# A change to a kernel

A Trainium2 kernel in raw Bass for eight cores. Each change is traced through the code before it is run; then its result is given, and at the end why.

## The inputs

The reference program's inputs, by name, type and shape, before any split over the cores:

~~~text
L0_attn_hidden_states: float32 [8, 512, 128]
L0_attn_Wq: float32 [128, 128]
L0_attn_bq: float32 [128]
L0_attn_Wk: float32 [128, 128]
L0_attn_bk: float32 [128]
L0_attn_Wv: float32 [128, 128]
L0_attn_bv: float32 [128]
L0_attn_Wo: float32 [128, 128]
L0_attn_bo: float32 [128]
L0_attn_dist_emb: float32 [73, 8]
L0_ffn_Win: float32 [128, 64]
L0_ffn_bin_: float32 [64]
L0_ffn_W1: float32 [64, 16]
L0_ffn_b1: float32 [64, 16]
L0_ffn_W2: float32 [64, 16]
L0_ffn_b2: float32 [64]
L0_ffn_Wout: float32 [64, 128]
L0_ffn_bout: float32 [128]
~~~

## The kernel

This version passes the check below. Parts that the changes do not touch are left out, as marked.

~~~python
from contextlib import ExitStack
import numpy as np
import concourse.bass as bass
from concourse import mybir
from concourse.bass_utils import run_bass_kernel_spmd
F32 = mybir.dt.float32
F16 = mybir.dt.float16
ALU = mybir.AluOpType
ACT = mybir.ActivationFunctionType
AX_X = mybir.AxisListType.X
NCORES = 8
L, H = 512, 128
NH, D = 16, 8
LEFT, RIGHT = 64, 8
NPOS = LEFT + RIGHT + 1
M, INNER = 64, 16
P = 128
LT = L // P
LN_EPS = 1e-5
SCALE = float(D) ** -0.5
VW = 16
GQ = 16
NPAIR = L // GQ
HG = NH // 2
CH = 64
NCH = L // CH
GC = CH // GQ
BQ = 32
NEXP = NCH * LT
UNITS = [(2 * lt + n, rt) for lt, halves in enumerate((((1, 3, 2, 0), (0, 1, 3, 2)), ((3, 0, 1, 2), (1, 2, 0, 3)),
                                                        ((0, 1, 2, 3), (2, 3, 1, 0)), ((2, 3, 0, 1), (2, 3, 0, 1))))
         for n, rts in enumerate(halves) for rt in rts]
UNIT_AT = {u: i for i, u in enumerate(UNITS)}
VALUES = [sorted((max(UNIT_AT[2 * lt, rt], UNIT_AT[2 * lt + 1, rt]), rt) for rt in range(LT)) for lt in range(LT)]
EARLY = 2
SPREAD = [0, 2, 1, 3, 4, 5, 6, 7]
J = 4
NBLK = L // J
CB = CH // J
PARTS = 4
MROW = 3 * 2 * D
RBEG = GQ + RIGHT
RTILE = P
KR, KL = 0, L - RBEG
KW = KL + L
KT0 = RTILE - RBEG
TW = KW - KT0
TL = L - RTILE
TA = TL + P
YOFF = P + LEFT - J
YL = YOFF + P
YROFF = -J
YR = P + J
YLEN = YL + YR
E_WQ, E_WK, E_ID, E_COL = 0, H, 2 * H, 3 * H
COL_BQ, COL_BK, COL_EL, COL_ER, COL_BIN, COL_B2, COL_BV = range(7)
NCOL = 7
E_M4 = E_COL + NCOL
E_M8 = E_M4 + J
E_TL, E_TR, E_LO, E_NLO = (E_M8 + HG + n for n in range(4))
E_END = E_M8 + HG + 4
L_WV, L_WO, L_WIN, L_WOUT = 0, H, 2 * H, 2 * H + M
L_ROW = L_WOUT + 2 * H
L_W1 = L_ROW + 2 * H
L_B1, L_W2 = L_W1 + INNER, L_W1 + 2 * INNER
L_END = L_W1 + 3 * INNER
Q_BANK, K_BANK = 0, 1
B0 = 3
O_BANK = 7
AHEAD = 7
VSTEP = AHEAD + LT + 1
BLOCKS, NORM, OUT = range(3)
def events():
    ev = []
    for lt in range(LT):
        done = VSTEP + 2 * LT * lt + LT
        ev += [(done - 1, BLOCKS, lt), (done, NORM, lt), (done + 1, OUT, lt)]
    return ev
EVENTS = events()
NSTEP = EVENTS[-1][0] + 1
def row_chunk(k):
    if k == NPAIR - 1:
        return NCH - 1
    return k // GC - 1 if k % GC == 0 and GC <= k < NPAIR else None
def ring_banks(k):
    return [Q_BANK, 2] + ([K_BANK] if k >= 2 else []) + ([O_BANK] if k <= VSTEP - 2 else [])
def ring_plan():
    order = [2, Q_BANK, O_BANK, K_BANK]
    user, plan = {}, {}
    for k in range(NPAIR):
        for who in [("max", 2 * k), ("max", 2 * k + 1)] + ([("row", row_chunk(k))] if row_chunk(k) is not None else []):
            bank = next(b for b in order if b in ring_banks(k))
            plan[who] = bank, user.get(bank)
            user[bank] = who
            order.remove(bank)
            order.append(bank)
    return plan, user
PLAN, _ = ring_plan()
def last_user(banks, before):
    return max(n for (what, n), (bank, _) in PLAN.items() if what == "max" and bank in banks and n < 2 * before)
def in_band(rt, first, n):
    lt = first // P
    if rt == lt:
        return True
    if rt < lt:
        return rt * P + P - 1 > first - LEFT
    return rt * P < first + n - 1 + RIGHT
def build(nc, x, early, late, toep_raw, out):
    q_d = [nc.dram_tensor(f"q_heads_{n}", [2, 4, 2, D, L], F16, kind="Internal").ap() for n in ("hi", "lo")]
    k_d = [nc.dram_tensor(f"keys_{n}", [2, 4, 2 * D, TW], F16, kind="Internal").ap() for n in ("hi", "lo")]
    with ExitStack() as ctx:
        def sb(name, shape, dt=F32):
            return ctx.enter_context(nc.sbuf_tensor(name, shape, dt))
        def pb(name, shape):
            return ctx.enter_context(nc.psum_tensor(name, shape, F32))
        def sem(name):
            return ctx.enter_context(nc.semaphore(name))
        base = sb("base", [P, LT, H])
        ew = sb("ew", [P, E_END])
        lw = sb("lw", [P, L_END])
# ... lines 121 to 145 left out
        qjh = sb("qjh", [P, J, NBLK], F16)
        qjl = sb("qjl", [P, J, NBLK], F16)
        ident16 = sb("ident16", [P, P], F16)
        sel = sb("sel", [P, 2, NH, PARTS, D], F16)
        bd = sb("bd", [P, NPAIR, GQ // J, HG, J], F16)
        kst = sb("kst", [P, 4, TW], F16)
        qbd = sb("qbd", [P, 4, 2, L], F16)
        vrow = sb("vrow", [P, LT, NH, VW])
        prob = sb("prob", [P, 2, LT, P // BQ, NH, BQ])
        oblk = sb("oblk", [P, LT * (P // 32), 32])
        rden = sb("rden", [P, NH])
        onorm = sb("onorm", [P, P // 32, LT, D])
        bvb = sb("bvb", [P, P])
        bvo = sb("bvo", [P, H])
        oT = sb("oT", [P, P])
        mcol = sb("mcol", [P, NCH, 2, 2, GC // 2], F16)
        mrow = sb("mrow", [GC, 2, 2 * P], F16)
        rows = sb("rows", [P, H])
        s_in = sb("s_in", [P, L // 2])
        relu = sb("relu", [P, INNER, L // 2])
        gT = sb("gT", [P, L // 2])
        ps = pb("ps", [P, 8, L])
        ps_b, ps_o = ps[:, B0:B0 + 4], ps[:, O_BANK]
        ident = ew[:, E_ID:E_ID + P]
        def col(n):
            return ew[:, E_COL + n:E_COL + n + 1]
        d_x0, d_x1, d_early, d_late, d_toep = sem("d_x0"), sem("d_x1"), sem("d_early"), sem("d_late"), sem("d_toep")
# ... lines 173 to 176 left out
        q_full, k_full, v_full, s_full, b_sel = sem("q_full"), sem("k_full"), sem("v_full"), sem("s_full"), sem("b_sel")
        c_qn, c_qnl, c_qjl, c_kh, c_kl, c_toep, c_toepl = (sem(n) for n in ("c_qn", "c_qnl", "c_qjl", "c_kh", "c_kl", "c_toep", "c_toepl"))
        c_sel, c_bqc, h_turn, c_id = sem("c_sel"), sem("c_bqc"), sem("h_turn"), sem("c_id")
        c_v, c_s, c_base, c_rows, c_m4 = sem("c_v"), sem("c_s"), sem("c_base"), sem("c_rows"), sem("c_m4")
        c_qj, c_bd, c_qbd0, c_kst0, c_po = sem("c_qj"), sem("c_bd"), sem("c_qbd0"), sem("c_kst0"), sem("c_po")
        c_bq0, c_bqp, c_bq1, c_bqh = sem("c_bq0"), sem("c_bqp"), sem("c_bq1"), sem("c_bqh")
        c_bd0, c_m8, c_eps = sem("c_bd0"), sem("c_m8"), sem("c_eps")
        b_hi = sem("b_hi")
        a_full, a_free, b_full, e_done = sem("a_full"), sem("a_free"), sem("b_full"), sem("e_done")
        p_done, s_rec, c_blk, c_norm, c_oT, c_bvb, bvo_full, c_bvo = (sem(n) for n in ("p_done", "s_rec", "c_blk", "c_norm", "c_oT", "c_bvb", "bvo_full", "c_bvo"))
        w_full, w_free, o_full, o_ev = sem("w_full"), sem("w_free"), sem("o_full"), sem("o_ev")
        c_idle = sem("c_idle")
        r_full, g_step, d_out = sem("r_full"), sem("g_step"), sem("d_out")
        d_m = [sem("d_m0"), sem("d_m1")]
        NQDMA = 12
        NG = 10
        RELU0 = 8
        def out_cols(i):
            return slice(2 * P, 3 * P) if i == 2 else slice(0, P)
        def out_bank(i):
            return ps_o if i < LT - 1 else ps_b[:, 2]
        def load_diagonal(eng, a, x):
            for g in range(2):
                for r in range(2):
                    row = 64 * g + 2 * D * a + D * r
                    eng.dma_start(qbd[row:row + D, :, r], q_d[x][g, :, r].rearrange("s d q -> d s q")).then_inc(d_qbd, 16)
        def load_keys(eng, a, x, k0, k1, landed):
            for g in range(2):
                row = 64 * g + 2 * D * a
                eng.dma_start(kst[row:row + 2 * D, :, k0:k1], k_d[x][g, :, :, k0:k1].rearrange("s r k -> r s k")).then_inc(landed, 16)
        def spread_heads(op, c):
            shape = [P, CB, HG, J]
            return op(bd[:, GC * c:GC * (c + 1)].rearrange("p u b h j -> p (u b) h j"),
                      qnh[:, CH * c:CH * (c + 1)].rearrange("p (b j) -> p b j", j=J).unsqueeze(2).broadcast_to(shape),
                      m8h[:].unsqueeze(1).unsqueeze(3).broadcast_to(shape), ALU.mult)
        def spread_blocks(op, to, frm, b0, b1):
            shape = [P, b1 - b0, NH, J]
            return op(to[:, b0:b1], frm.unsqueeze(3).broadcast_to(shape), m4h[:].unsqueeze(1).unsqueeze(1).broadcast_to(shape), ALU.mult)
        with nc.Block() as block:
            @block.sync
            def _(sp):
                for n, d_x in ((0, d_x0), (2, d_x1)):
                    sp.dma_start(base[:, n:n + 2], x[n * P:(n + 2) * P].rearrange("(t p) f -> p t f", p=P)).then_inc(d_x, 16)
                sp.wait_ge(d_x1, 16)
                sp.dma_start(traw[:], toep_raw).then_inc(d_toep, 16)
                sp.dma_start(lw[:], late).then_inc(d_late, 16)
                sp.wait_ge(c_qn, 1)
                sp.dma_start(q_d[0].rearrange("g s r d q -> (g s r d) q"), qnh[:]).then_inc(d_q[0], 16)
                sp.wait_ge(d_q[0], 16)
                sp.wait_ge(c_qbd0, 1)
                load_diagonal(sp, 0, 0)
                sp.wait_ge(c_qnl, 1)
                sp.dma_start(q_d[1].rearrange("g s r d q -> (g s r d) q"), qnl[:]).then_inc(d_q[1], 16)
                load_diagonal(sp, 1, 0)
                sp.wait_ge(d_k[1], 16)
                sp.wait_ge(c_kst0, 1)
                load_keys(sp, 1, 1, 0, TA, d_kst)
                sp.wait_ge(d_q[1], 16)
                load_diagonal(sp, 2, 1)
                for c in range(NCH):
                    if c == 1:
                        sp.wait_ge(d_k2[0], 16)
                        load_keys(sp, 0, 0, TA, TW, d_kst2)
                        load_keys(sp, 2, 0, TA, TW, d_kst2)
                        sp.wait_ge(d_k2[1], 16)
                        load_keys(sp, 1, 1, TA, TW, d_kst2)
                    sp.wait_ge(w_free, c + 1)
                    for u in range(2):
                        dst = bass.AP(qbd, MROW * 8 * L + CH * c + 2 * GQ * u, [[64 * 8 * L, 2], [L, HG], [1, 2 * GQ]])
                        src = bass.AP(mrow, (u * 2 + c % 2) * 2 * P, [[2 * 4 * P, 2], [2 * GQ, HG], [1, 2 * GQ]])
                        sp.dma_start(dst, src).then_inc(d_m[c % 2], 16)
                for n in range(LT):
                    sp.wait_ge(o_ev, max(n, 2) + 1)
                    sp.dma_start(out[n * P:(n + 1) * P], base[:, n]).then_inc(d_out, 16)
                sp.wait_ge(d_out, 16 * LT)
            @block.gpsimd
            def _(pool):
                ones = float(np.array([0x3C003C00], np.uint32).view(np.float32)[0])
                nc.gpsimd.memset(kst[:].rearrange("p s k -> p (s k)").bitcast(F32), ones).then_inc(c_kst0, 1)
                nc.gpsimd.memset(sel[:].rearrange("p x h a d -> p (x h a d)").bitcast(F32), 0.0).then_inc(c_sel, 1)
                nc.gpsimd.memset(qbd[:].rearrange("p s r q -> p (s r q)").bitcast(F32), 0.0).then_inc(c_qbd0, 1)
                pool.wait_ge(d_early, 16)
                nc.gpsimd.tensor_copy(m4h[:], ew[:, E_M4:E_M4 + J]).then_inc(c_m4, 1)
                nc.gpsimd.tensor_copy(m8h[:], ew[:, E_M8:E_M8 + HG]).then_inc(c_m8, 1)
                nc.gpsimd.tensor_copy(ident16[:], ident).then_inc(c_id, 1)
                pool.wait_ge(c_sel, 1)
                for x, a in ((0, 0), (0, 1), (1, 2)):
                    nc.gpsimd.tensor_copy(sel[:, x, :, a], ident.rearrange("p (h d) -> p h d", d=D)).then_inc(c_sel, 1)
                nc.gpsimd.tensor_copy(bvb[:], col(COL_BV).broadcast_to([P, P])).then_inc(c_bvb, 1)
                pool.wait_ge(d_late, 16)
                nc.gpsimd.tensor_tensor(rows[:], lw[:, L_ROW:L_ROW + H], lw[:, L_ROW + H:L_ROW + 2 * H], ALU.add).then_inc(c_rows, 1)
                pool.wait_ge(c_m4, 1)
                pool.wait_ge(c_m8, 1)
                pool.wait_ge(c_qn, 1)
                pool.wait_ge(c_bd0, 1)
                spread_heads(nc.gpsimd.tensor_tensor, 1).then_inc(c_bd, 1)
                pool.wait_ge(c_bqh, 1)
                for b0, b1 in ((4, 8), (8, 16), (16, 24), (24, 32)):
                    spread_blocks(nc.gpsimd.tensor_tensor, bq1, bqh[:, :, b0:b1].rearrange("p h b -> p b h"), b0, b1).then_inc(c_bq1, 1)
                for n in (2, 3):
                    spread_heads(nc.gpsimd.tensor_tensor, n).then_inc(c_bd, 1)
                pool.wait_ge(c_bqc, 4)
                for n in SPREAD:
                    if n == NCH - 1:
                        pool.wait_ge(c_xn, LT)
                        pool.wait_ge(c_rows, 1)
                        pool.wait_ge(c_bvo, 1)
                        nc.gpsimd.tensor_tensor(rows[:], rows[:], bvo[:], ALU.add).then_inc(c_rows, 1)
                        pool.wait_ge(c_rows, 2)
                        nc.gpsimd.tensor_tensor(base[:], base[:], rows[:].unsqueeze(1).broadcast_to([P, LT, H]), ALU.add).then_inc(c_base, 1)
                    if n > 3:
                        spread_heads(nc.gpsimd.tensor_tensor, n).then_inc(c_bd, 1)
                    for b in (CB * n, CB * n + 8):
                        spread_blocks(nc.gpsimd.tensor_tensor, bq3, bqc[:, :, b:b + 8].rearrange("p h b -> p b h"), b, b + 8).then_inc(c_bqp, 1)
                w2 = lw[:, L_W2:L_W2 + INNER].unsqueeze(2).broadcast_to([P, INNER, L // 2])
                n = 0
                for first in (0, INNER // 2):
                    pool.wait_ge(r_full, first + INNER // 2)
                    half = relu[:, first:first + INNER // 2]
                    nc.gpsimd.tensor_tensor(half, half, w2[:, first:first + INNER // 2], ALU.mult).then_inc(g_step, 1)
                    n += 1
                    for m in (4, 2, 1):
                        pool.wait_ge(g_step, n)
                        nc.gpsimd.tensor_tensor(half[:, 0:m], half[:, 0:m], half[:, m:2 * m], ALU.add).then_inc(g_step, 1)
                        n += 1
                    if first == 0:
                        pool.wait_ge(g_step, n)
                        nc.gpsimd.tensor_scalar(relu[:, 0], relu[:, 0], 1.0, col(COL_B2), ALU.mult, ALU.add).then_inc(g_step, 1)
                        n += 1
                pool.wait_ge(g_step, n)
                nc.gpsimd.tensor_tensor(gT[:], relu[:, 0], relu[:, INNER // 2], ALU.add).then_inc(g_step, 1)
            @block.tensor
            def _(pe):
                def wait_bank(before):
                    if before:
                        what, n = before
                        pe.wait_ge(a_free if what == "max" else w_free, n + 1)
                def max_order(p):
                    return [(s, PLAN["max", 2 * p + n][0]) for n, s in enumerate((1, 0))]
                def max_base(p):
                    order = max_order(p)
                    for n in range(2):
                        wait_bank(PLAN["max", 2 * p + n][1])
                    if p % GC == 0 and p > 0:
                        pe.wait_ge(c_bd, p // GC)
# ... lines 322 to 348 left out
                def near(i):
                    c, rt = UNITS[i]
                    return [q for q in range(CH * c, CH * c + CH, J) if in_band(rt, q, J)]
                def exp_banks(i):
                    return [ps_b[:, 2 * (i % 2) + n].rearrange("p (h q) -> p h q", q=BQ) for n in range(2)]
# ... lines 354 to 386 left out
                def exp_rel(i):
                    c, rt = UNITS[i]
                    lt, q0 = c * CH // P, CH * c
                    y0 = YL + P * rt + YROFF if rt > lt else P * rt + YOFF
                    for q in near(i):
                        n, at = (q - q0) // BQ, q % BQ
                        m = nc.tensor.matmul(exp_banks(i)[n][:, :, at:at + J], toep[:, y0 - q:y0 - q + P], bq3[:, q // J],
                                             start=False, stop=True, skip_group_check=True)
                        if q == near(i)[-1]:
                            m.then_inc(b_full, 1)
                def values(lt, n):
                    last, rt = VALUES[lt][n]
                    if n == 0:
                        if lt:
                            pe.wait_ge(o_ev, lt)
                        else:
                            pe.wait_ge(a_free, last_user((O_BANK,), NPAIR) + 1)
                    pe.wait_ge(e_done, last + 1)
                    for h in range(NH):
                        m = nc.tensor.matmul(ps_o[32 * (h % 4):32 * (h % 4) + VW, h // 4 * P:(h // 4 + 1) * P], vrow[:, rt, h],
                                             prob[:, lt % 2, rt, :, h], start=(n == 0 and h < 4), stop=(n == LT - 1),
                                             skip_group_check=True, tile_position=(0, 32 * (h % 4)))
                    m.then_inc(p_done, 1)
                def row(c):
                    bank, before = PLAN["row", c]
                    wait_bank(before)
                    pe.wait_ge(a_free, 2 * GC * (c + 1))
                    for n in range(2):
                        m = nc.tensor.matmul(ps[0:GC, bank, n * P:(n + 1) * P], mcol[:, c, n].rearrange("p s u -> p (s u)"), ident16[:],
                                             start=(n == 0), stop=True, skip_group_check=True)
                    m.then_inc(w_full, 1)
                def event(what, i):
                    to = out_bank(i)
                    def mlp(n):
                        o = L_WOUT + n // 2 * H
                        nc.tensor.matmul(to[:, out_cols(n) if n == LT - 1 else slice(n * P, (n + 1) * P)], gT[:, n % 2 * P:(n % 2 + 1) * P], lw[:, o:o + H],
                                         start=(n in (0, LT - 1)), stop=(n < 2), skip_group_check=True)
                    if what == NORM and i == LT - 1:
                        mlp(i)
                    if what == OUT:
                        if i == 2:
                            pe.wait_ge(g_step, NG)
                            pe.wait_ge(c_blk, i + 1)
                            for n in (0, 1, 2):
                                mlp(n)
                        pe.wait_ge(c_oT, i + 1)
                        nc.tensor.matmul(to[:, out_cols(i)], oT[:], lw[:, L_WO:L_WO + H], start=(i < 2), stop=True,
                                         skip_group_check=True).then_inc(o_full, 1)
                def keep_busy(n, bank, cols=L):
                    for _ in range(n):
                        nc.tensor.matmul(ps[:, bank, 0:cols], idle[:, 0:P], idle[:, 0:cols], start=True, stop=True)
                pe.wait_ge(c_idle, 1)
                keep_busy(10, 2)
                pe.wait_ge(d_x1, 16)
                keep_busy(9, 2)
                pe.wait_ge(d_early, 16)
                for n in range(LT):
                    pe.wait_ge(c_xn, n + 1)
                    nc.tensor.transpose(ps_b[:, n, 0:P], xn[:, n], ident).then_inc(t_full, 1)
                pe.wait_ge(c_xTa, 1)
                pe.wait_ge(c_xTd, 1)
# ... lines 448 to 453 left out
                m.then_inc(q_full, 1)
                nc.tensor.matmul(ps[:, K_BANK], ew[:, E_WK:E_WK + H], xT[:], start=True, stop=True).then_inc(k_full, 1)
                def select(x, heads):
                    for h in heads:
                        for j in range(J):
                            o = h % 4 * NBLK
                            m = nc.tensor.matmul(ps_b[32 * j:32 * j + 32, h // 4, o:o + NBLK],
                                                 sel[:, x, h].rearrange("p a d -> p (a d)"), (qjl if x else qjh)[:, j],
                                                 start=(x == 0 and h % 4 == 0), stop=True, skip_group_check=True, tile_position=(0, 32 * j))
                    return m
                pe.wait_ge(c_sel, 4)
                pe.wait_ge(c_qj, 1)
                select(0, range(NH)).then_inc(b_hi, 1)
                pe.wait_ge(d_late, 16)
                pe.wait_ge(c_po, 2)
# ... lines 469 to 477 left out
                for k in range(NSTEP):
# ... lines 479 to 484 left out
                        wait_bank(before)
                        keep_busy(2, bank)
                    i = k - AHEAD
                    if i == 0:
                        max_base(k)
                        max_rel(k)
                        pe.wait_ge(d_kst, 16 * 6)
                        pe.wait_ge(d_qbd, 16 * NQDMA)
                        pe.wait_ge(c_v, 1)
                        pe.wait_ge(c_bvo, 1)
                        pe.wait_ge(c_bqc, 4)
                    if i == 2 * LT:
                        pe.wait_ge(d_kst2, 16 * 6)
                    if 0 <= i < NEXP:
                        exp_scores(i, 0)
                    if k < NPAIR and i != 0:
                        max_base(k)
                    if 0 <= i < NEXP:
                        exp_scores(i, 1)
# ... lines 504 to 520 left out
                            m.then_inc(b_sel, 1)
                    if k in (3, 4):
                        if k == 3:
                            pe.wait_ge(c_bqc, 1)
                        for n in (2 * k - 6, 2 * k - 5):
                            m = nc.tensor.matmul(ps_b[:, 0, n * P:(n + 1) * P], xT[:, n * P:(n + 1) * P], lw[:, L_WV:L_WV + H],
                                                 start=(n == 0), stop=True, skip_group_check=True)
                        if k == 4:
                            m.then_inc(v_full, 1)
                            pe.wait_ge(c_bvb, 1)
                            pe.wait_ge(c_bqc, 4)
                            nc.tensor.matmul(ps_b[:, 3, 0:H], bvb[:], lw[:, L_WO:L_WO + H], start=True, stop=True).then_inc(bvo_full, 1)
                    for step, what, n in EVENTS:
                        if step == k:
                            event(what, n)
            @block.vector
            def _(dve):
                def row(c):
                    dve.wait_ge(w_full, c + 1)
                    if c >= 2:
                        dve.wait_ge(d_m[c % 2], 16 * 2 * (c // 2))
                    src = ps[0:GC, PLAN["row", c][0], 0:2 * P]
                    nc.vector.tensor_copy(mrow[:, c % 2].rearrange("m (h x j) -> m x h j", h=HG, j=J),
                                          src.rearrange("m (x h j) -> m x h j", h=HG, j=J)).then_inc(w_free, 1)
                def event(what, i):
                    if what == BLOCKS:
                        dve.wait_ge(p_done, LT * (i + 1))
                        nc.vector.transpose(oblk[:].rearrange("p b c -> p (b c)"), ps_o).then_inc(c_blk, 1)
                    if what == NORM:
                        dve.wait_ge(c_blk, i + 1)
                        nc.vector.reciprocal(rden[:], oblk[:, :, D]).then_inc(s_rec, 1)
                        dve.wait_ge(s_rec, i + 1)
                        shape = [P, LT, P // 32, D]
                        nc.vector.tensor_tensor(onorm[:].rearrange("p b a d -> p a b d"), oblk[:, :, 0:D].rearrange("p (a b) d -> p a b d", a=LT),
                                                rden[:].rearrange("p (a b) -> p a b", a=LT).unsqueeze(3).broadcast_to(shape), ALU.mult).then_inc(c_norm, 1)
                        dve.wait_ge(c_norm, i + 1)
                        nc.vector.transpose(oT[:], onorm[:].rearrange("p b a d -> p (b a d)")).then_inc(c_oT, 1)
                    if what == OUT:
                        dve.wait_ge(o_full, i + 1)
                        to = out_bank(i)
                        if i == 0:
                            dve.wait_ge(c_base, 1)
                        n = 0 if i == 2 else i
                        tiles, sums = base[:, n:i + 1], to[:, 0:(i - n + 1) * P].rearrange("p (t f) -> p t f", f=P)
                        nc.vector.tensor_tensor(tiles, tiles, sums, ALU.add).then_inc(o_ev, 1)
                nc.vector.memset(idle[:].bitcast(F32), 0.0).then_inc(c_idle, 1)
                nc.vector.memset(eps[:], LN_EPS).then_inc(c_eps, 1)
                nc.vector.memset(vrow[:, :, :, D:VW], 1.0).then_inc(c_po, 1)
                nc.vector.memset(ps_o, 0.0).then_inc(c_po, 1)
                dve.wait_ge(d_early, 16)
                for n, e in enumerate((E_TL, E_TR)):
                    nc.vector.tensor_scalar(colc[:, n:n + 1], ew[:, e:e + 1], ew[:, E_NLO:E_NLO + 1], None, ALU.mult).then_inc(c_col, 1)
                nc.vector.scalar_tensor_tensor(out=colc[:, 2:3], in0=col(COL_ER), scalar=col(COL_EL), in1=col(COL_BK),
                                               op0=ALU.subtract, op1=ALU.add).then_inc(c_col, 1)
                for n in range(LT):
                    if n % 2 == 0:
                        dve.wait_ge((d_x0, d_x1)[n // 2], 16)
                    m = nc.vector.bn_stats(stats[:, n], base[:, n])
                m.then_inc(c_stats, 1)
                dve.wait_ge(c_stats, 1)
                for n in range(LT):
                    m = nc.vector.bn_aggr(mv[:, n], stats[:, n])
                m.then_inc(c_stats, 1)
                dve.wait_ge(c_stats, 2)
                nc.vector.tensor_scalar(var[:], mv[:, :, 1], LN_EPS, None, ALU.add).then_inc(c_var, 1)
                dve.wait_ge(c_var, 1)
                dve.wait_ge(c_std, 1)
                nc.vector.reciprocal(tmp[:, 0], std[:]).then_inc(c_rstd, 1)
                dve.wait_ge(c_rstd, 1)
                nc.vector.scalar_tensor_tensor(out=tmp[:, 1], in0=tmp[:, 0], scalar=-0.5, in1=tmp[:, 0], op0=ALU.mult, op1=ALU.mult).then_inc(c_rstd, 1)
                dve.wait_ge(c_rstd, 2)
                nc.vector.tensor_tensor(tmp[:, 2], tmp[:, 1], var[:], ALU.mult).then_inc(c_rstd, 1)
                dve.wait_ge(c_rstd, 3)
                nc.vector.scalar_tensor_tensor(out=rstd[:], in0=tmp[:, 2], scalar=1.5, in1=tmp[:, 0], op0=ALU.add, op1=ALU.mult).then_inc(c_rstd, 1)
                dve.wait_ge(c_rstd, 4)
                for n in range(LT):
                    nc.vector.tensor_scalar(xn[:, n], base[:, n], mv[:, n, 0:1], rstd[:, n:n + 1], ALU.subtract, ALU.mult).then_inc(c_xn, 1)
                for n in (1, 3):
                    dve.wait_ge(t_full, n + 1)
                    nc.vector.tensor_copy(xT[:, n * P:(n + 1) * P], ps_b[:, n, 0:P]).then_inc(c_xTd, 1)
                dve.wait_ge(c_toep, 2)
                for y0, y1, e in ((0, YL, E_TL), (YL, YLEN, E_TR)):
                    nc.vector.scalar_tensor_tensor(out=toep[:, y0:y1], in0=traw[:, y0:y1], scalar=ew[:, e:e + 1],
                                                   in1=tlow[:, y0:y1], op0=ALU.subtract, op1=ALU.subtract).then_inc(c_toepl, 1)
                dve.wait_ge(c_m8, 1)
                dve.wait_ge(c_qn, 1)
                spread_heads(nc.vector.tensor_tensor, 0).then_inc(c_bd0, 1)
# ... lines 608 to 635 left out
            def _(act):
# ... lines 637 to 643 left out
                for n in (0, 2):
                    act.wait_ge(t_full, n + 1)
                    nc.scalar.copy(xT[:, n * P:(n + 1) * P], ps_b[:, n, 0:P]).then_inc(c_xTa, 1)
                act.wait_ge(d_toep, 16)
                act.wait_ge(c_col, 2)
# ... lines 649 to 651 left out
                act.wait_ge(q_full, 1)
                nc.scalar.activation(qnh[:], ps[:, Q_BANK], ACT.Identity, bias=col(COL_BQ), scale=1.0).then_inc(c_qn, 1)
                nc.scalar.activation(qjh[:], ps[:, Q_BANK].rearrange("p (b j) -> p j b", j=J), ACT.Identity, bias=col(COL_BQ), scale=1.0).then_inc(c_qj, 1)
                act.wait_ge(k_full, 1)
                act.wait_ge(c_col, 3)
                nc.scalar.activation(kh[:, KL:KW], ps[:, K_BANK], ACT.Identity, bias=col(COL_BK), scale=1.0).then_inc(c_kh, 1)
                nc.scalar.activation(kh[:, KR:KL], ps[:, K_BANK, RBEG:L], ACT.Identity, bias=colc[:, 2:3], scale=1.0).then_inc(c_kh, 1)
                act.wait_ge(c_kh, 2)
                act.dma_start(k_d[0].rearrange("g s r k -> (g s r) k")[:, 0:TA], kh[:, KT0:KT0 + TA]).then_inc(d_k[0], 16)
                act.wait_ge(c_bq0, 1)
                nc.scalar.copy(bqh[:].rearrange("p (n h) b -> p n h b", h=4),
                               ps_b.rearrange("p n (h b) -> p n h b", h=4)[:, :, :, 0:EARLY * CB]).then_inc(c_bqh, 1)
                act.wait_ge(s_full, 1)
                nc.scalar.activation(s_in[:], ps_o[:, 0:L // 2], ACT.Identity, bias=col(COL_BIN), scale=1.0).then_inc(c_s, 1)
                act.wait_ge(c_qjl, 1)
                nc.scalar.copy(qnl[:].rearrange("p (b j) -> p b j", j=J), qjl[:].rearrange("p j b -> p b j")).then_inc(c_qnl, 1)
                act.wait_ge(c_kl, 2)
                act.dma_start(k_d[1].rearrange("g s r k -> (g s r) k")[:, 0:TA], kl[:, 0:TA]).then_inc(d_k[1], 16)
# ... lines 670 to 673 left out
                for n in range(4):
                    nc.scalar.copy(bqc[:, 4 * n:4 * n + 4].rearrange("p h b -> p (h b)"), ps_b[:, n]).then_inc(c_bqc, 1)
                    if n == 1:
                        load_keys(act, 2, 0, 0, TA, d_kst)
# ... lines 678 to 680 left out
                def mlp_relu(k):
                    nc.scalar.activation(relu[:, k], s_in[:], ACT.Relu, bias=lw[:, L_B1 + k:L_B1 + k + 1],
                                         scale=lw[:, L_W1 + k:L_W1 + k + 1]).then_inc(r_full, 1)
                act.wait_ge(c_s, 1)
                act.wait_ge(d_late, 16)
                for k in range(RELU0 // 2):
                    mlp_relu(k)
                act.wait_ge(v_full, 1)
                nc.scalar.copy(vrow[:, :, :, 0:D], ps_b[:, 0].rearrange("p (n h d) -> p n h d", n=LT, h=NH)).then_inc(c_v, 1)
                act.wait_ge(bvo_full, 1)
                nc.scalar.copy(bvo[:], ps_b[:, 3, 0:H]).then_inc(c_bvo, 1)
                for k in range(RELU0 // 2, RELU0):
                    mlp_relu(k)
                for i in range(NEXP):
                    c, rt = UNITS[i]
                    lt = c * CH // P
                    act.wait_ge(b_full, i + 1)
                    if lt >= 2:
                        act.wait_ge(p_done, LT * (lt - 2) + [r for _, r in VALUES[lt - 2]].index(rt) + 1)
                    q = c % 2 * 2
                    dst = prob[:, lt % 2, rt, q:q + 2]
                    src = ps_b[:, 2 * (i % 2):2 * (i % 2) + 2].rearrange("p n m -> p (n m)")
                    if any(in_band(rt, first, J) for first in range(c * CH, c * CH + CH, J)):
                        dst, src = dst.rearrange("p n h q -> p (n h q)"), src
                    else:
                        dst, src = dst.rearrange("p n h q -> p h n q"), src.rearrange("p (h n q) -> p h n q", n=2, q=BQ)
                    nc.scalar.activation(dst, src, ACT.Exp, scale=SCALE).then_inc(e_done, 1)
                    if i % 2 and i // 2 < INNER - RELU0:
                        mlp_relu(RELU0 + i // 2)
def lay_out(a):
    def f(name):
        return np.asarray(a[name])
    emb = f("L0_attn_dist_emb")
    p = np.arange(P)
    part = p // D % PARTS
    low = (part == 1).astype(np.float32)
    early = np.concatenate([
        f("L0_attn_Wq").T, f("L0_attn_Wk").T, np.eye(P, dtype=np.float32),
        f("L0_attn_bq")[:, None], f("L0_attn_bk")[:, None], emb[0][p % D][:, None], emb[NPOS - 1][p % D][:, None],
        f("L0_ffn_bin_")[p % M][:, None], f("L0_ffn_b2")[p % M][:, None],
        f("L0_attn_bv").reshape(LT, NH // LT, D).transpose(1, 0, 2).reshape(H)[:, None], (p[:, None] // 32 == np.arange(J)).astype(np.float32),
        (p[:, None] // D % HG == np.arange(HG)).astype(np.float32),
        np.where(part < 3, emb[0][p % D], 0)[:, None], np.where(part < 3, emb[NPOS - 1][p % D], 0)[:, None],
        low[:, None], -low[:, None]], axis=1)
    wout = np.zeros((P, 2, H), np.float32)
    for h in range(2):
        wout[M * h:M * h + M, h] = f("L0_ffn_Wout")
    rows = [np.broadcast_to(f(n)[None], (P, H)) for n in ("L0_attn_bo", "L0_ffn_bout")]
    inner = [np.concatenate([f(n)] * 2, axis=0) for n in ("L0_ffn_W1", "L0_ffn_b1", "L0_ffn_W2")]
    wo = f("L0_attn_Wo").T.reshape(LT, NH // LT, D, H).transpose(1, 0, 2, 3).reshape(H, H)
    late = np.concatenate([f("L0_attn_Wv").T, wo, f("L0_ffn_Win"), wout.reshape(P, 2 * H), *rows, *inner], axis=1)
    y = np.concatenate([np.arange(YL) - YOFF, np.arange(YR) - YROFF])
    at = np.clip(y[None] - (p // 32)[:, None], -LEFT, RIGHT) + LEFT
    raw = np.where(part[:, None] < 3, emb[at, (p % D)[:, None]], 0).astype(np.float32)
    return {n: np.ascontiguousarray(v) for n, v in (("early", early), ("late", late), ("toep_raw", raw))}
def build_program():
    nc = bass.Bass("TRN2", target_bir_lowering=False)
    shapes = (("x", [L, H]), ("early", [P, E_END]), ("late", [P, L_END]), ("toep_raw", [P, YLEN]))
    ins = [nc.dram_tensor(n, s, F32, kind="ExternalInput").ap() for n, s in shapes]
    build(nc, *ins, nc.dram_tensor("out", [L, H], F32, kind="ExternalOutput").ap())
    return nc
def kernel(**inputs):
    hidden = np.asarray(inputs["L0_attn_hidden_states"])
    weights = lay_out(inputs)
    per_core = [{"x": np.ascontiguousarray(hidden[c]), **weights} for c in range(NCORES)]
    r = run_bass_kernel_spmd(build_program(), per_core, core_ids=list(range(NCORES)))
    return np.stack([r.results[c]["out"] for c in range(NCORES)])
~~~

## The check

Each version is built for the chip and then run in the instruction-level simulator with its race detector on. The run must end, and the outputs must be finite and agree with the reference within bounds. A version can fail by a data race, a semaphore race, a deadlock, NaN or inf, wrong values, a read of memory that it has not written, or a refusal by the build. The simulator fills memory that was never written with NaN and refuses most reads of bytes that still belong to an earlier tile. The race detector takes semaphore waits and drains, with what follows from them, as order. Queue order serves between TensorE's matmuls and transposes, except in the row-tile case below; on another engine it does not order a compute instruction's write after an earlier compute instruction's read, whatever the distance. It also counts as data races, when nothing orders them, two engines on one PSUM bank and 32-partition quadrant, reads included; two matmuls from different row tiles of one tiling mode into one bank and quadrant; and two Pool instructions in which different Q7 cores both read or both write the same 16 partitions, the cores being counted from each operand's start partition. A wait on an engine's compute instruction covers its earlier compute instructions. Most reads of SBUF or PSUM bytes last written under another tensor's name are refused, padding included.

## Change 1, to the kernel above

~~~diff
--- before.py
+++ after.py
@@ -69,12 +69,16 @@
 O_BANK = 7
 AHEAD = 7
 VSTEP = AHEAD + LT + 1
-BLOCKS, NORM, OUT = range(3)
+SUMS, TURN, OUT, BLOCKS, NORM = range(5)
+LATE = 2
 def events():
     ev = []
     for lt in range(LT):
         done = VSTEP + 2 * LT * lt + LT
-        ev += [(done - 1, BLOCKS, lt), (done, NORM, lt), (done + 1, OUT, lt)]
+        if lt < LATE:
+            ev += [(done, SUMS, lt), (done + 1, TURN, lt), (done + 2, OUT, lt)]
+        else:
+            ev += [(done - 1, BLOCKS, lt), (done, NORM, lt), (done + 1, OUT, lt)]
     return ev
 EVENTS = events()
 NSTEP = EVENTS[-1][0] + 1
@@ -152,11 +156,12 @@
         qbd = sb("qbd", [P, 4, 2, L], F16)
         vrow = sb("vrow", [P, LT, NH, VW])
         prob = sb("prob", [P, 2, LT, P // BQ, NH, BQ])
+        osb = sb("osb", [P, L])
+        rden = sb("rden", [P, NH])
+        onorm = sb("onorm", [P, LT, NH // LT, D])
         oblk = sb("oblk", [P, LT * (P // 32), 32])
-        rden = sb("rden", [P, NH])
-        onorm = sb("onorm", [P, P // 32, LT, D])
+        onblk = sb("onblk", [P, P // 32, LT, D])
         bvb = sb("bvb", [P, P])
-        bvo = sb("bvo", [P, H])
         oT = sb("oT", [P, P])
         mcol = sb("mcol", [P, NCH, 2, 2, GC // 2], F16)
         mrow = sb("mrow", [GC, 2, 2 * P], F16)
@@ -183,7 +188,8 @@
         c_bd0, c_m8, c_eps = sem("c_bd0"), sem("c_m8"), sem("c_eps")
         b_hi = sem("b_hi")
         a_full, a_free, b_full, e_done = sem("a_full"), sem("a_free"), sem("b_full"), sem("e_done")
-        p_done, s_rec, c_blk, c_norm, c_oT, c_bvb, bvo_full, c_bvo = (sem(n) for n in ("p_done", "s_rec", "c_blk", "c_norm", "c_oT", "c_bvb", "bvo_full", "c_bvo"))
+        p_done, o_free, s_rec = sem("p_done"), sem("o_free"), sem("s_rec")
+        p_half, c_blk, c_norm, c_oT, c_bvb = sem("p_half"), sem("c_blk"), sem("c_norm"), sem("c_oT"), sem("c_bvb")
         w_full, w_free, o_full, o_ev = sem("w_full"), sem("w_free"), sem("o_full"), sem("o_ev")
         c_idle = sem("c_idle")
         r_full, g_step, d_out = sem("r_full"), sem("g_step"), sem("d_out")
@@ -194,7 +200,9 @@
         def out_cols(i):
             return slice(2 * P, 3 * P) if i == 2 else slice(0, P)
         def out_bank(i):
-            return ps_o if i < LT - 1 else ps_b[:, 2]
+            return ps_o if i < LATE else ps[:, K_BANK if i == LATE else Q_BANK]
+        def n_out(i):
+            return 3 * min(i + 1, LATE) + max(i + 1 - LATE, 0)
         def load_diagonal(eng, a, x):
             for g in range(2):
                 for r in range(2):
@@ -246,7 +254,7 @@
                         src = bass.AP(mrow, (u * 2 + c % 2) * 2 * P, [[2 * 4 * P, 2], [2 * GQ, HG], [1, 2 * GQ]])
                         sp.dma_start(dst, src).then_inc(d_m[c % 2], 16)
                 for n in range(LT):
-                    sp.wait_ge(o_ev, max(n, 2) + 1)
+                    sp.wait_ge(o_ev, n_out(max(n, LATE)))
                     sp.dma_start(out[n * P:(n + 1) * P], base[:, n]).then_inc(d_out, 16)
                 sp.wait_ge(d_out, 16 * LT)
             @block.gpsimd
@@ -280,9 +288,6 @@
                     if n == NCH - 1:
                         pool.wait_ge(c_xn, LT)
                         pool.wait_ge(c_rows, 1)
-                        pool.wait_ge(c_bvo, 1)
-                        nc.gpsimd.tensor_tensor(rows[:], rows[:], bvo[:], ALU.add).then_inc(c_rows, 1)
-                        pool.wait_ge(c_rows, 2)
                         nc.gpsimd.tensor_tensor(base[:], base[:], rows[:].unsqueeze(1).broadcast_to([P, LT, H]), ALU.add).then_inc(c_base, 1)
                     if n > 3:
                         spread_heads(nc.gpsimd.tensor_tensor, n).then_inc(c_bd, 1)
@@ -397,8 +402,10 @@
                 def values(lt, n):
                     last, rt = VALUES[lt][n]
                     if n == 0:
-                        if lt:
-                            pe.wait_ge(o_ev, lt)
+                        if lt > LATE:
+                            pe.wait_ge(c_blk, lt - LATE)
+                        elif lt:
+                            pe.wait_ge(o_ev, n_out(lt - 1))
                         else:
                             pe.wait_ge(a_free, last_user((O_BANK,), NPAIR) + 1)
                     pe.wait_ge(e_done, last + 1)
@@ -406,6 +413,8 @@
                         m = nc.tensor.matmul(ps_o[32 * (h % 4):32 * (h % 4) + VW, h // 4 * P:(h // 4 + 1) * P], vrow[:, rt, h],
                                              prob[:, lt % 2, rt, :, h], start=(n == 0 and h < 4), stop=(n == LT - 1),
                                              skip_group_check=True, tile_position=(0, 32 * (h % 4)))
+                        if lt == LT - 1 and n == LT - 1 and h == NH // 2 - 1:
+                            m.then_inc(p_half, 1)
                     m.then_inc(p_done, 1)
                 def row(c):
                     bank, before = PLAN["row", c]
@@ -419,18 +428,33 @@
                     to = out_bank(i)
                     def mlp(n):
                         o = L_WOUT + n // 2 * H
-                        nc.tensor.matmul(to[:, out_cols(n) if n == LT - 1 else slice(n * P, (n + 1) * P)], gT[:, n % 2 * P:(n % 2 + 1) * P], lw[:, o:o + H],
+                        nc.tensor.matmul(to[:, slice(n * P, (n + 1) * P) if n < LT - 1 else out_cols(n)], gT[:, n % 2 * P:(n % 2 + 1) * P], lw[:, o:o + H],
                                          start=(n in (0, LT - 1)), stop=(n < 2), skip_group_check=True)
-                    if what == NORM and i == LT - 1:
-                        mlp(i)
+                    if what == SUMS:
+                        pe.wait_ge(o_free, i + 1)
+                        for qd in range(4):
+                            m = nc.tensor.transpose(to[:, qd * P:(qd + 1) * P], osb[:, qd * P:(qd + 1) * P], ident)
+                        m.then_inc(o_full, 1)
+                    if what == TURN:
+                        pe.wait_ge(o_ev, 3 * i + 1)
+                        nc.tensor.transpose(to[:, 0:P], onorm[:].rearrange("p r a d -> p (r a d)"), ident).then_inc(o_full, 1)
+                    if what == NORM:
+                        if i == LATE:
+                            pe.wait_ge(a_free, 2 * NPAIR)
+                            pe.wait_ge(w_free, NCH)
+                            pe.wait_ge(g_step, NG)
+                            pe.wait_ge(c_bvb, 1)
+                            for n in range(LT - 1):
+                                mlp(n)
+                        else:
+                            mlp(i)
+                        nc.tensor.matmul(to[:, out_cols(i)], bvb[:], lw[:, L_WO:L_WO + H], start=False, stop=False, skip_group_check=True)
                     if what == OUT:
-                        if i == 2:
-                            pe.wait_ge(g_step, NG)
-                            pe.wait_ge(c_blk, i + 1)
-                            for n in (0, 1, 2):
-                                mlp(n)
-                        pe.wait_ge(c_oT, i + 1)
-                        nc.tensor.matmul(to[:, out_cols(i)], oT[:], lw[:, L_WO:L_WO + H], start=(i < 2), stop=True,
+                        if i < LATE:
+                            pe.wait_ge(o_ev, 3 * i + 2)
+                        else:
+                            pe.wait_ge(c_oT, i - LATE + 1)
+                        nc.tensor.matmul(to[:, out_cols(i)], oT[:], lw[:, L_WO:L_WO + H], start=(i < LATE), stop=True,
                                          skip_group_check=True).then_inc(o_full, 1)
                 def keep_busy(n, bank, cols=L):
                     for _ in range(n):
@@ -491,7 +515,6 @@
                         pe.wait_ge(d_kst, 16 * 6)
                         pe.wait_ge(d_qbd, 16 * NQDMA)
                         pe.wait_ge(c_v, 1)
-                        pe.wait_ge(c_bvo, 1)
                         pe.wait_ge(c_bqc, 4)
                     if i == 2 * LT:
                         pe.wait_ge(d_kst2, 16 * 6)
@@ -527,9 +550,6 @@
                                                  start=(n == 0), stop=True, skip_group_check=True)
                         if k == 4:
                             m.then_inc(v_full, 1)
-                            pe.wait_ge(c_bvb, 1)
-                            pe.wait_ge(c_bqc, 4)
-                            nc.tensor.matmul(ps_b[:, 3, 0:H], bvb[:], lw[:, L_WO:L_WO + H], start=True, stop=True).then_inc(bvo_full, 1)
                     for step, what, n in EVENTS:
                         if step == k:
                             event(what, n)
@@ -543,21 +563,35 @@
                     nc.vector.tensor_copy(mrow[:, c % 2].rearrange("m (h x j) -> m x h j", h=HG, j=J),
                                           src.rearrange("m (x h j) -> m x h j", h=HG, j=J)).then_inc(w_free, 1)
                 def event(what, i):
+                    to = out_bank(i)
+                    if what == SUMS:
+                        dve.wait_ge(o_full, 3 * i + 1)
+                        sums = to.rearrange("p (h i) -> p h i", h=NH)
+                        nc.vector.reciprocal(rden[:], sums[:, :, D]).then_inc(s_rec, 1)
+                        dve.wait_ge(s_rec, i + 1)
+                        shape = [P, NH // LT, LT, D]
+                        nc.vector.tensor_tensor(onorm[:].rearrange("p r a d -> p a r d"), sums[:, :, 0:D].rearrange("p (a r) d -> p a r d", r=LT),
+                                                rden[:].rearrange("p (a r) -> p a r", r=LT).unsqueeze(3).broadcast_to(shape), ALU.mult).then_inc(o_ev, 1)
+                    if what == TURN:
+                        dve.wait_ge(o_full, 3 * i + 2)
+                        nc.vector.tensor_scalar(oT[:], to[:, 0:P], col(COL_BV), None, ALU.add).then_inc(o_ev, 1)
                     if what == BLOCKS:
-                        dve.wait_ge(p_done, LT * (i + 1))
-                        nc.vector.transpose(oblk[:].rearrange("p b c -> p (b c)"), ps_o).then_inc(c_blk, 1)
+                        halves = 1 if i < LT - 1 else 2
+                        for n in range(halves):
+                            dve.wait_ge(*((p_half, 1) if n < halves - 1 else (p_done, LT * (i + 1))))
+                            w = L // halves
+                            nc.vector.transpose(oblk[:].rearrange("p b c -> p (b c)")[:, n * w:(n + 1) * w], ps_o[:, n * w:(n + 1) * w]).then_inc(c_blk, 1)
                     if what == NORM:
-                        dve.wait_ge(c_blk, i + 1)
+                        dve.wait_ge(c_blk, 1 if i < LT - 1 else 3)
                         nc.vector.reciprocal(rden[:], oblk[:, :, D]).then_inc(s_rec, 1)
                         dve.wait_ge(s_rec, i + 1)
                         shape = [P, LT, P // 32, D]
-                        nc.vector.tensor_tensor(onorm[:].rearrange("p b a d -> p a b d"), oblk[:, :, 0:D].rearrange("p (a b) d -> p a b d", a=LT),
+                        nc.vector.tensor_tensor(onblk[:].rearrange("p b a d -> p a b d"), oblk[:, :, 0:D].rearrange("p (a b) d -> p a b d", a=LT),
                                                 rden[:].rearrange("p (a b) -> p a b", a=LT).unsqueeze(3).broadcast_to(shape), ALU.mult).then_inc(c_norm, 1)
-                        dve.wait_ge(c_norm, i + 1)
-                        nc.vector.transpose(oT[:], onorm[:].rearrange("p b a d -> p (b a d)")).then_inc(c_oT, 1)
+                        dve.wait_ge(c_norm, i - LATE + 1)
+                        nc.vector.transpose(oT[:], onblk[:].rearrange("p b a d -> p (b a d)")).then_inc(c_oT, 1)
                     if what == OUT:
-                        dve.wait_ge(o_full, i + 1)
-                        to = out_bank(i)
+                        dve.wait_ge(o_full, n_out(i))
                         if i == 0:
                             dve.wait_ge(c_base, 1)
                         n = 0 if i == 2 else i
@@ -687,10 +721,13 @@
                     mlp_relu(k)
                 act.wait_ge(v_full, 1)
                 nc.scalar.copy(vrow[:, :, :, 0:D], ps_b[:, 0].rearrange("p (n h d) -> p n h d", n=LT, h=NH)).then_inc(c_v, 1)
-                act.wait_ge(bvo_full, 1)
-                nc.scalar.copy(bvo[:], ps_b[:, 3, 0:H]).then_inc(c_bvo, 1)
                 for k in range(RELU0 // 2, RELU0):
                     mlp_relu(k)
+                def take_sums(lt):
+                    act.wait_ge(p_done, LT * (lt + 1))
+                    if lt:
+                        act.wait_ge(o_full, 3 * lt - 2)
+                    nc.scalar.copy(osb[:], ps_o).then_inc(o_free, 1)
                 for i in range(NEXP):
                     c, rt = UNITS[i]
                     lt = c * CH // P
@@ -707,6 +744,8 @@
                     nc.scalar.activation(dst, src, ACT.Exp, scale=SCALE).then_inc(e_done, 1)
                     if i % 2 and i // 2 < INNER - RELU0:
                         mlp_relu(RELU0 + i // 2)
+                    if i % (2 * LT) == 0 and 0 < i <= 2 * LT * LATE:
+                        take_sums(i // (2 * LT) - 1)
 def lay_out(a):
     def f(name):
         return np.asarray(a[name])
~~~

### Trace

1. The hunks in order.
 - Constants: events become SUMS, TURN, OUT for lt 0 and 1, and BLOCKS, NORM, OUT for lt 2 and 3.
 - Buffers: adds `osb`, `onblk`; reshapes `onorm`; drops `bvo`.
 - Semaphores: adds `o_free`, `p_half`; drops `bvo_full`, `c_bvo`.
 - `out_bank`: bank 7 for i<2, bank 1 for i=2, bank 0 for i=3; `n_out` counts `o_full`/`o_ev`.
 - SP: output waits use `n_out`.
 - Pool: the `bvo` add and its waits go.
 - PE `values`: new first wait, and `p_half` at h=7 of the last call.
 - PE `event`: SUMS, TURN, NORM and OUT rewritten.
 - PE steps: the `c_bvo` wait and the `bvo` matmul go.
 - DVE `event`: SUMS and TURN added, BLOCKS split in halves for lt 3.
 - ACT: `bvo` copy gone, `take_sums` added after units 8 and 16.

2. Event steps. VSTEP is 7+4+1 = 12, so `done` is 16, 24, 32, 40. SUMS, TURN, OUT fall at 16, 17, 18 and at 24, 25, 26. BLOCKS, NORM, OUT fall at 31, 32, 33 and at 39, 40, 41. NSTEP is 42. The lines that call `values` are left out.

3. `n_out` gives 3, 6, 7, 8. PE raises `o_full` in SUMS, TURN and OUT for i<2 (six), then once per OUT (7, 8). DVE raises `o_ev` in the same pattern. SP waits 7, 7, 7, 8. These counts agree.

4. Is the bank 7 chain for lt 0 and 1 ordered? `take_sums` waits `p_done` 4 or 8, copies `ps_o`, and raises `o_free`. PE SUMS waits `o_free, i + 1` before writing bank 7. DVE waits `o_full` 3i+1 and reads; its `o_ev` 3i+1 releases PE TURN; `o_full` 3i+2 releases the DVE add; `o_ev` 3i+2 releases PE OUT; `o_full` 3i+3 releases the DVE sum. `values(1,0)` waits `o_ev` 3 and `values(2,0)` waits 6. Each handover has its wait.

5. Could `take_sums` deadlock? It follows unit 8, and values(0,3) needs only units of lt 0, indices up to 7, so `p_done` 4 does not depend on later ACT work. The second, after unit 16, waits `p_done` 8, which needs units up to 15, and `o_full` 1, from the first SUMS. No cycle appears in the printed lines.

6. Layout of the SUMS path. `ps_o` holds head h at rows 32*(h%4), columns (h//4)*128. Transposing block qd puts head 4*qd+h%4 at 32 columns each, which `"p (h i) -> p h i"` with h=16 reads; column D is the sum, since `vrow` is 1.0 from D up. `onorm` index r*32+a*8+d with h=4a+r matches `wo`, whose reshape and transpose give (r, a, d). `COL_BV` has the same order, so the per-partition add in TURN is right. Rows 16 to 31 of each quadrant carry old finite data and are not used.

7. Bias for lt 2 and 3. `bvb` is bv broadcast over columns, so the matmul with `L_WO` adds bv@Wo to each row. On bank 1, `mlp(0)` starts, `mlp(1)` and `mlp(2)` find cleared bits and overwrite, then `bvb` and `oT` accumulate in columns 256 to 383. DVE OUT i=2 sums columns 0 to 383 into base tiles 0 to 2. On bank 0 `mlp(3)` starts at columns 0 to 127. The values hold.

8. Banks 1 and 0 after the ring: PE NORM i=2 waits `a_free` 64, `w_free` 8, `g_step` 10 and `c_bvb`. `g_step` totals 5+4+1 = 10. The bodies of `max_base` and `max_rel` are left out in part, but `a_free` at 2*NPAIR covers the last maximum read.

9. Removed waits. On PE `c_bvo` guarded `ps_b[:, 3]`, whose extra users, the `bvo` matmul and ACT's `bvo` copy, are also gone; `c_bqc` 4 and `c_v` remain. Pool keeps `c_rows` 1 for `rows`. Nothing is left open.

10. Buffers reused on DVE. `rden` at i=1 follows the wait on `o_full` 3 or more, itself after `o_ev` 1. `onorm` is rewritten after `o_full` 2 was seen. `oblk` at lt 3 follows `c_norm` 1. `onblk` at lt 3 follows `o_full` 7, which PE raised after `c_oT` 1. `oT` likewise. `osb` is rewritten after `o_full` 1.

11. BLOCKS at lt 2: `halves` is 1, DVE waits `p_done` 12, transposes all of `ps_o`, and raises `c_blk` to 1. `values(3,0)` waits `c_blk` 1 before writing bank 7 again. Ordered.

12. BLOCKS at lt 3: `halves` is 2. For n=0 the wait is `(p_half, 1)`, and the read is `ps_o[:, 0:256]` over all 128 partitions. `p_half` is raised when `lt == LT - 1 and n == LT - 1 and h == NH // 2 - 1`, at h=7. What is PE doing then? The same loop goes on to h=8..15, writing rows 32*(h%4) to +15, columns 256 to 511 of the same `ps_o`. One partition's bank is 2 KiB, 512 fp32, so both halves lie in bank 7, and the rows touch all four quadrants.

13. Does any line order h=8..15 against that first transpose? PE has no wait between h=7 and h=15; `pe.wait_ge(e_done, last + 1)` stands before the loop. DVE's wait on `p_done` 16 comes only for n=1, after the first transpose is issued. The columns are disjoint, but the Trainium skill's PSUM page puts the collision at bank and 32-partition quadrant, at any address within it, and asks for guarding by bank. The check counts exactly this pair as a data race. Nothing closes it.

14. Remaining: `c_blk` reaches 3 for NORM at lt 3, correct. The first transpose's columns 0 to 255 themselves are complete, as matmuls finish in order, so values would be sound apart from the collision. Operands are legal: each DVE instruction has at most one PSUM tensor input, and Pool touches none.

15. Weighing: counts, layout and bank handovers all hold except the split read. It conflicts on every schedule, because no wait separates the DVE read from eight PE matmuls in bank 7. The forecast is a data race, reported as a PSUM bank conflict between the last `values` call and the first half transpose.

Verdict before the run: it fails with a data race (chance of passing: 4 in 100).

### Result

The version failed with a data race.

~~~text
PsumBankConflict: PSUM bank conflict (core 0): DVE READ(ps) and the earlier PE WRITE(ps) both use PSUM bank 7, partitions 0-31, and nothing orders them: the earlier instruction is PE instruction #1384 and engine DVE is only synchronized with PE instructions through #1379.
Prior Instruction I-1792 :  PE Matmult out=[dt.float32@ps_set+3968:[[4096, 16], [1, 128]]] in=[dt.float32@prob_set+10624:[[16384, 128], [512, 4], [1, 32]], dt.float32@vrow_set+448:[[1024, 128], [1, 16]]] start_tensor_calc=False stop_tensor_calc=True tile_size=(128, 32) tile_position=(0, 0) 
Current Instruction I-2034 : DVE StreamTranspose out=[dt.float32@oblk_set:[[512, 128], [1, 256]]] in=[dt.float32@ps_set+3584:[[4096, 128], [1, 256]]]  update:S[c_blk]++1
~~~

## Trying a fix

Steps 12 and 13 found it: PE #1379 matches the h=7 matmul carrying `p_half`, and #1384 is h=12, writing bank 7, partitions 0-31, at ps+3968. The half transpose reading ps+3584 needs `p_done` 16, raised after h=15; disjoint columns do not separate the accesses.

~~~diff
--- before.py
+++ after.py
@@ -190,5 +190,5 @@
         a_full, a_free, b_full, e_done = sem("a_full"), sem("a_free"), sem("b_full"), sem("e_done")
         p_done, o_free, s_rec = sem("p_done"), sem("o_free"), sem("s_rec")
-        p_half, c_blk, c_norm, c_oT, c_bvb = sem("p_half"), sem("c_blk"), sem("c_norm"), sem("c_oT"), sem("c_bvb")
+        c_blk, c_norm, c_oT, c_bvb = sem("c_blk"), sem("c_norm"), sem("c_oT"), sem("c_bvb")
         w_full, w_free, o_full, o_ev = sem("w_full"), sem("w_free"), sem("o_full"), sem("o_ev")
         c_idle = sem("c_idle")
@@ -414,6 +414,4 @@
                                              prob[:, lt % 2, rt, :, h], start=(n == 0 and h < 4), stop=(n == LT - 1),
                                              skip_group_check=True, tile_position=(0, 32 * (h % 4)))
-                        if lt == LT - 1 and n == LT - 1 and h == NH // 2 - 1:
-                            m.then_inc(p_half, 1)
                     m.then_inc(p_done, 1)
                 def row(c):
@@ -579,5 +577,5 @@
                         halves = 1 if i < LT - 1 else 2
                         for n in range(halves):
-                            dve.wait_ge(*((p_half, 1) if n < halves - 1 else (p_done, LT * (i + 1))))
+                            dve.wait_ge(p_done, LT * (i + 1))
                             w = L // halves
                             nc.vector.transpose(oblk[:].rearrange("p b c -> p (b c)")[:, n * w:(n + 1) * w], ps_o[:, n * w:(n + 1) * w]).then_inc(c_blk, 1)
~~~

Both half transposes now follow `p_done` 16, so all sixteen matmuls of the last `values` call have left bank 7. `c_blk` still reaches 3, and the final matmul depends on no DVE transpose of lt 3, so the wait closes no cycle. No other use of `p_half` is printed. The chief risk is a second fault in left-out lines, hidden by this late one; the other printed handovers recount correctly. Chance of passing: 91 in 100.

The patched version passed the check.

The pass confirms that waiting for `p_done` 16 removes the conflict; the patched version was not run on a chip. The patch cures the fault but gives up the overlap: both halves wait for the same count. Keeping an overlap would need the matmuls still to come to write another bank, or only quadrants that the first transpose does not read. The forecast's "final matmul" holds only for `values`: the OUT matmul of lt 3 waits for `c_oT` 2, raised after DVE's transposes, without a cycle.

## Why change 1 failed

The deciding rule is stated by the check and by the Trainium skill's PSUM page: two engines on one bank and quadrant must be ordered, whatever the columns. The passing kernel had the same matmul loop, but its one transpose waited for `p_done` at `LT * (i + 1)`.

A chip is exposed too: per that page, where the two accesses overlap in time the hardware raises `PSUM_COLLISION`, the run ends with status 1004, and the colliding reads mostly return wrong data (not run).

The trace in hindsight. Steps 12 and 13 decided it, and both hold.

Recounted and confirmed: `n_out` 3, 6, 7, 8; `done` 16, 24, 32, 40; `g_step` 10; `c_blk` 3.

Step 2 leaves the calls of `values` open, and step 8 partly rests on the left-out bodies of `max_base` and `max_rel`. The patched version's pass leaves the bank 7, bank 1 and bank 0 handovers of steps 4, 7 and 8, the deadlock question of step 5 and the reuse of step 10 without objection in the simulator.

To carry over. When a wait on a whole PSUM result is split so that a reader starts at half, check whether the producer's remaining matmuls still write any quadrant that the reader reads in the same 2 KiB bank; disjoint columns do not separate them.
